# A change to a kernel

A Trainium2 kernel in Tile. Each change is traced through the code before it is run; then its result is given, and at the end why.

## The inputs

From the reference program:

~~~python
kernel_name = 'mk_sandwich_d2_jaxref_r4_1eff1b'
~~~

The reference program's inputs, by name, type and shape:

~~~text
L0_attn_x: float32 [8, 1024, 256]
L0_attn_Wq1: float32 [256, 256]
L0_attn_Wq2: float32 [256, 256]
L0_attn_Wk1: float32 [256, 256]
L0_attn_Wk2: float32 [256, 256]
L0_attn_Wv: float32 [256, 512]
L0_attn_Wo: float32 [512, 256]
L0_attn_lq1: float32 [16, 16]
L0_attn_lk1: float32 [16, 16]
L0_attn_lq2: float32 [16, 16]
L0_attn_lk2: float32 [16, 16]
L0_ffn_W1: float32 [1024, 256]
L0_ffn_b1: float32 [1024]
L0_ffn_W2: float32 [256, 1024]
L0_ffn_b2: float32 [256]
L1_attn_W1: float32 [256, 512]
L1_attn_b1: float32 [512]
L1_attn_W2: float32 [256, 256]
L1_attn_b2: float32 [256]
L1_attn_conv_shared_weight: float32 [16, 15]
L1_ffn_gate_w: float32 [16, 256]
L1_ffn_gate_b: float32 [16]
L1_ffn_We1: float32 [16, 256, 128]
L1_ffn_be1: float32 [16, 128]
L1_ffn_We2: float32 [16, 128, 256]
L1_ffn_be2: float32 [16, 256]
L1_ffn_We3: float32 [16, 256, 128]
L1_ffn_be3: float32 [16, 128]
L1_ffn_ws1: float32 [256, 256]
L1_ffn_bs1: float32 [256]
L1_ffn_ws2: float32 [256, 256]
L1_ffn_bs2: float32 [256]
L1_ffn_ws3: float32 [256, 256]
L1_ffn_bs3: float32 [256]
~~~

## The kernel

This version passes the check below. Parts that the changes do not touch are left out, as marked.

~~~python
import math
from contextlib import ExitStack
import concourse.bass as bass
import concourse.tile as tile
from concourse import mybir
from concourse.bass import ds
from concourse.masks import make_causal_mask, make_identity
from concourse._compat import with_exitstack
F32 = mybir.dt.float32
BF16 = mybir.dt.bfloat16
F32R = mybir.dt.float32r
I32 = mybir.dt.int32
# ... lines 13 to 15 left out
AX = mybir.AxisListType
PSUM = bass.MemoryType.PSUM
P = 128
# ... lines 19 to 31 left out
):
    nc = tc.nc
    B, T, D = x.shape
    NB = T // P
    ND = D // P
    H, HD = lq1.shape
# ... lines 38 to 42 left out
    TAPS = cw.shape[1]
    PAD = TAPS // 2
    E = gate_w.shape[0]
    NG = 4
    TG = 512
    GB = TG // P
    NGRP = T // TG
    const = ctx.enter_context(tc.tile_pool(name="const", bufs=1))
    small = ctx.enter_context(tc.tile_pool(name="small", bufs=3))
    dram = ctx.enter_context(tc.tile_pool(name="dram", bufs=1, space=bass.MemoryType.DRAM))
    x1 = dram.tile([B, T, D], F32, name="x1")
    f1d = dram.tile([P, ND, FF], F32, name="f1d")
    f2d = dram.tile([P, NF, D], F32, name="f2d")
    wall = dram.tile([E, P, 3 * D + 2], F32, name="wall")
    zd = dram.tile([B * T, D], F32, name="zd")
    xnd = [dram.tile([2 * T, D], F32, name=f"xnd{g}") for g in range(B // 2)]
    yd = [dram.tile([4 * T + (E - 1) * P, D], F32, name=f"yd{k}") for k in range(2)]
# ... lines 60 to 62 left out
    nc.vector.tensor_copy(ident16, ident)
    causal = const.tile([P, P], F32, name="causal")
    make_causal_mask(nc, causal, mask_val=NEG)
    causal16 = const.tile([P, P], BF16, name="causal16")
    nc.vector.tensor_copy(causal16, causal)
    ones = const.tile([P, P], F32, name="ones")
# ... lines 69 to 74 stand in the diff
        rstd = small.tile([P, n], F32, tag=f"rstd{tag}", name="rstd")
        nc.gpsimd.tensor_tensor(rstd, ve, nhalf[:, :n], ALU.pow)
        return rstd
    def ln_transposed(xb, n0, dst, c0, work, psum, xn_tag="xn", psum_tag="pt", xn_bufs=None):
        st = small.tile([P, GB, 6], F32, tag="lnst", name="lnst")
        mv = small.tile([P, GB, 2], F32, tag="lnmv", name="lnmv")
        for n in range(GB):
            nc.vector.bn_stats(st[:, n, :], xb[:, n0 + n, :])
        for n in range(GB):
            nc.vector.bn_aggr(mv[:, n, :], st[:, n, :])
        rstd = inv_std(mv[:, :, 1], GB, "ln")
        xn = work.tile([P, GB, D], F32, tag=xn_tag, name="xn", bufs=xn_bufs)
        for n in range(GB):
            nc.vector.tensor_scalar(
                xn[:, n, :], xb[:, n0 + n, :], mv[:, n, 0:1], rstd[:, n : n + 1],
                ALU.subtract, ALU.mult,
            )
        for dc in range(ND):
            pt = psum.tile([P, TG], F32, tag=psum_tag, name="pt")
            for n in range(GB):
                nc.tensor.transpose(
                    pt[:, n * P : (n + 1) * P], xn[:, n, dc * P : (dc + 1) * P], ident
                )
            if dc % 2 == 0:
                nc.scalar.copy(dst[:, dc, c0 : c0 + TG], pt)
            else:
                nc.vector.tensor_copy(dst[:, dc, c0 : c0 + TG], pt)
    def ln_halves(xb, n0, hi, lo, work, psum):
        st = small.tile([P, GB, 6], F32, tag="lnst", name="lnst")
        mv = small.tile([P, GB, 2], F32, tag="lnmv", name="lnmv")
# ... lines 105 to 108 left out
        rstd = inv_std(mv[:, :, 1], GB, "ln")
        xn = work.tile([P, GB, D], F32, tag="xn", name="xn")
# ... lines 111 to 115 left out
        for dc in range(ND):
            pt = psum.tile([P, TG], F32, tag="pt", name="pt")
# ... lines 118 to 123 left out
    def add_normed(y, xs, work, store=None):
        st = small.tile([P, 6], F32, tag="arst", name="arst")
        nc.vector.bn_stats(st, y)
        mv = small.tile([P, 2], F32, tag="armv", name="armv")
        nc.vector.bn_aggr(mv, st)
        rstd = inv_std(mv[:, 1:2], 1, "ar")
        yn = work.tile([P, D], F32, tag="yn", name="yn")
        nc.vector.tensor_scalar(yn, y, mv[:, 0:1], rstd, ALU.subtract, ALU.mult)
        nc.gpsimd.tensor_tensor(xs, xs, yn, ALU.add)
        if store is not None:
            nc.sync.dma_start(store, xs)
    nrow = NF + C1.shape[1] // P + 2 * E + 2 * (ws1.shape[1] // P)
    biasT = const.tile([P, nrow], F32, name="biasT")
    col = {}
    with ExitStack() as L:
        wp = L.enter_context(tc.tile_pool(name="attn_w", bufs=1))
        p1 = L.enter_context(tc.tile_pool(name="attn_1", bufs=1))
        p2 = L.enter_context(tc.tile_pool(name="attn_2", bufs=2))
# ... lines 142 to 145 left out
        NQ = H // 2
# ... lines 147 to 151 left out
        scale = 1.0 / math.sqrt(HD)
# ... lines 153 to 167 left out
        for dc in range(ND):
# ... lines 169 to 197 left out
        def bias_columns():
# ... lines 199 to 211 left out
            pt = pm_tile("pt")
            nc.tensor.transpose(pt[:, :nrow], rows, ident[:nrow, :nrow])
            nc.vector.tensor_copy(biasT, pt[:, :nrow])
        now, waiting, count = [0], [], [0]
        def lazily(fn, columns, first, due):
            count[0] += 1
            waiting.append((now[0] + due, count[0], now[0] + first, columns, fn))
        def catch_up(room):
            for item in sorted(waiting):
                due, _, first, columns, fn = item
                if first <= now[0] and (due <= now[0] or columns <= room):
                    waiting.remove(item)
# ... lines 224 to 226 left out
        def ln_group(b, g):
# ... lines 228 to 231 left out
            st = small.tile([P, GB, 6], F32, tag="lnst", name="lnst")
            mv = small.tile([P, GB, 2], F32, tag="lnmv", name="lnmv")
            rstd = []
# ... lines 235 to 251 left out
            xnT = p2.tile([P, ND, TG], F32, tag="xnT", bufs=4, name="xnT")
            xnTs[b, g] = xnT
            for dc in range(ND):
                pt = pm_tile("pt")
# ... lines 256 to 261 left out
        def values(b, n):
            V = p2.tile([P, H, VD], F32, tag="V", bufs=16, name="V")
            pv = pm_tile("pv")
            for dc in range(ND):
                nc.tensor.matmul(
                    pv, xnTs[b, n // GB][:, dc, (n % GB) * P : (n % GB + 1) * P],
                    WV[:, dc, :, :].rearrange("p h v -> p (h v)"),
                    start=(dc == 0), stop=(dc == ND - 1),
                )
            nc.scalar.copy(V.rearrange("p h v -> p (h v)"), pv)
            nc.gpsimd.memset(V[:, :, VC:VD], 1.0)
            Vs[b, n] = V
            yield
        compact = {}
        def queries_keys(b, a):
# ... lines 277 to 279 left out
            for g in range(NGRP):
                w = TG // 2 if g == 0 else TG
                for W, C in ((WK, KC), (WQ, QC)):
                    raw = p2.tile([P, TG], F32, tag="raw", bufs=1, name="raw")
# ... lines 284 to 314 left out
        def max_rows(b, c):
# ... lines 316 to 321 left out
            pt = pm_tile("pt")
# ... lines 323 to 327 left out
            M = p2.tile([P, T], F32R, tag="M", name="M")
            for m in range(4):
                for s in range(2):
                    r0 = (2 * m + s) * NB
# ... lines 332 to 363 left out
                pt = pm_tile("pt")
# ... lines 365 to 386 left out
            mv = small.tile([P, 2], F32, tag="armv", name="armv")
            rstd = []
            def stats():
                st = small.tile([P, 6], F32, tag="arst", name="arst")
# ... lines 391 to 394 left out
            def add():
                nc.vector.tensor_scalar(y, y, mv[:, 0:1], rstd[0], ALU.subtract, ALU.mult)
                nc.gpsimd.tensor_tensor(xr, xr, y, ALU.add)
                nc.sync.dma_start(x1[b, i * P : (i + 1) * P, :], xr)
            lazily(stats, 600, 1, 3)
            yield
        def ternary(W, dst, tag):
# ... lines 402 to 404 left out
            hs = small.tile([P, 1], F32, tag=f"ths{tag}", bufs=1, name="tern_hs")
# ... lines 406 to 431 left out
            def signs(n):
                w = load(n)
                lo = p2.tile([P, 2 * P], F32, tag="tlo", bufs=1, name="tern_lo")
                wt = p2.tile([P, 2 * P], F32, tag="tt", bufs=1, name="tern_t")
# ... lines 436 to 440 left out
            wt = signs(0)
            yield
            for n, (r, c) in enumerate(src):
                pt = pm_tile("pt")
# ... lines 445 to 451 left out
                if n + 1 < len(src):
                    wt = signs(n + 1)
# ... lines 454 to 473 left out
        NS_ = len(blocks)
# ... lines 475 to 481 left out
        def max_scores(u):
            b, c = order[u // NS_]
            i, k0, w = units[u % NS_]
            Q, KH, KL = quads[b, c][:3]
# ... lines 486 to 512 left out
        def exponentials(t):
            b, c = order[t // NS_]
            g, kb = blocks[t % NS_]
            Q, KH, KL, M = quads[b, c]
# ... lines 517 to 546 left out
        def products(t, es):
# ... lines 548 to 550 left out
            last = GB * (g + 1) - 1
            if kb == 0:
                accs[t // NS_, g] = ps_v.tile([P, TG], F32, tag="acc", name="acc")
            acc = accs[t // NS_, g]
# ... lines 555 to 564 left out
        def combine(n, g):
# ... lines 566 to 569 left out
            pt = pm_tile("pt")
# ... lines 571 to 603 left out
        for b in range(B):
            n0 = b * NQ
# ... lines 606 to 632 left out
        for k, (W, dst) in enumerate(((F1, f1d), (F2, f2d))):
            spread(later(ternary, W, dst, k), free[18 * k : 18 * k + 18])
        total = NQT * NS_
        with tc.manual_schedule():
# ... lines 637 to 639 left out
            while t <= max(plan) or waiting:
# ... lines 641 to 654 left out
    xpool = ctx.enter_context(tc.tile_pool(name="x", bufs=1))
    X = []
    for b in range(B):
        xb = xpool.tile([P, NB, D], F32, tag=f"x{b}", name=f"x{b}")
        X.append(xb)
    def load_x(b):
        half = NB // 2
        for h in range(2):
            nc.scalar.dma_start(
                X[b][:, h * half : (h + 1) * half, :],
                x1[b, h * half * P : (h + 1) * half * P, :].rearrange("(n p) d -> p n d", p=P),
            )
    load_x(0)
    lw = ctx.enter_context(tc.tile_pool(name="late_w", bufs=1))
    FB2 = lw.tile([P, D], F32, name="FB2")
    nc.sync.dma_start(FB2, fb2.partition_broadcast(P))
    C1s = lw.tile([P, ND, 2 * D], F32, name="C1s")
# ... lines 672 to 684 stand in the diff
    S2 = lw.tile([P, NS, D], F32, name="S2")
    EB2 = lw.tile([E + 1, D], F32, name="EB2")
    GBs = lw.tile([P, E], F32, name="GBs")
    gw = lw.tile([E, D], F32, name="gw")
    gwT = lw.tile([P, ND, E], F32, name="gwT")
    def load_experts():
# ... lines 691 to 695 left out
        nc.gpsimd.dma_start(GBs, gate_b.partition_broadcast(P))
        nc.gpsimd.dma_start(gw, gate_w)
    with ExitStack() as L:
        p1 = L.enter_context(tc.tile_pool(name="ffn_1", bufs=1))
        p2 = L.enter_context(tc.tile_pool(name="ffn_2", bufs=2))
        p3 = L.enter_context(tc.tile_pool(name="ffn_3", bufs=3))
        ps_t = L.enter_context(tc.tile_pool(name="fps_t", bufs=2, space=PSUM))
        ps_h = L.enter_context(tc.tile_pool(name="fps_h", bufs=2, space=PSUM))
        ps_y = L.enter_context(tc.tile_pool(name="fps_y", bufs=2, space=PSUM))
        F1T = p1.tile([P, ND, FF], F32R, name="F1T")
# ... lines 706 to 710 left out
        for b in range(B):
            if b == 1:
                load_experts()
            for g in range(NGRP):
# ... lines 715 to 717 left out
                py = [ps_y.tile([P, 2, D], F32, tag=f"py{j}", name="py") for j in range(2)]
                for f in range(NF):
                    ph = ps_h.tile([P, TG], F32, tag="ph", name="ph")
                    for dc in range(ND):
                        for half in (xh, xl):
                            nc.tensor.matmul(
                                ph, F1T[:, dc, f * P : (f + 1) * P], half[:, dc, :],
                                start=(dc == 0 and half is xh),
                                stop=(dc == ND - 1 and half is xl),
                            )
                    fb = biasT[:, col["f1"] + f : col["f1"] + f + 1]
                    gl = p2.tile([P, TG], F32, tag="gl", name="gl")
                    nc.scalar.activation(gl, ph, AF.Gelu, bias=fb, scale=1.0)
                    hh = p3.tile([P, TG], F32R, tag="hh", name="hh")
                    nc.scalar.activation(hh, ph, AF.Gelu, bias=fb, scale=1.0)
                    hl = p3.tile([P, TG], F32R, tag="hl", name="hl")
                    nc.vector.tensor_tensor(hl, gl, hh.bitcast(F32), ALU.subtract)
                    for n in range(GB):
                        for half in (hh, hl):
                            nc.tensor.matmul(
                                py[n // 2][:, n % 2, :],
                                half[:, n * P : (n + 1) * P], F2T[:, f, :],
                                start=(f == 0 and n % 2 == 0 and half is hh),
                                stop=(f == NF - 1 and half is hl),
                                skip_group_check=True,
                            )
                for n in range(GB):
                    y = p2.tile([P, D], F32, tag="y", name="y")
# ... lines 746 to 817 stand in the diff
        LT = 2 * NT // P + E - 1
        EG = E // NG
        pt = ps_t.tile([P, TG], F32, tag="pt", name="pt")
        for dc in range(ND):
            nc.tensor.transpose(
                pt[:, dc * E : (dc + 1) * E], gw[:, dc * P : (dc + 1) * P], ident[:E, :E]
            )
        nc.vector.tensor_copy(gwT.rearrange("p c e -> p (c e)"), pt[:, : ND * E])
        tri = p1.tile([P, NG, NG], F32, name="tri")
# ... lines 827 to 829 left out
        rev = p1.tile([P, E], F32, name="rev")
        for e in range(E):
            nc.vector.memset(rev[:, e : e + 1], float(E - e))
        ahead = p1.tile([P, P], F32, name="ahead")
        nc.gpsimd.affine_select(
            out=ahead, in_=ones, compare_op=ALU.is_gt, fill=0.0, base=0,
            pattern=[[1, P]], channel_multiplier=-1,
        )
        def ramp(n, step, base, each, name):
            i = p1.tile([P, n], I32, name=f"{name}_i")
            nc.gpsimd.iota(i, pattern=[[step, n]], base=base, channel_multiplier=each)
            f = p1.tile([P, n], F32, name=name)
            nc.vector.tensor_copy(f, i)
            return f
        cols = ramp(P, 1, 0, 0, "cols")
        rows128 = ramp(NGB, P, 0, 0, "rows128")
# ... lines 846 to 894 stand in the diff
                    nc.tensor.matmul(
                        pl[:, n * E : (n + 1) * E],
                        xnT[:, dc, n * P : (n + 1) * P], gwT[:, dc, :],
                        start=(dc == 0), stop=(dc == ND - 1),
                    )
            lg = pl[:, : GB * E].rearrange("p (n e) -> p n e", e=E)
            def t(shape, tag):
                return p2.tile(shape, F32, tag=f"g_{tag}", name=f"g_{tag}")
            nm = t([P, GB], "nm")
            nc.vector.tensor_reduce(nm, lg, AX.X, ALU.max, negate=True)
            orig = t([P, GB, E], "orig")
            nc.vector.tensor_tensor(orig, lg, bc(nm, E), ALU.add)
            nc.scalar.activation(orig, orig, AF.Exp)
            yield
            hs = [None] * NS
            hs[0] = shared(xnT, 0)
            sm = t([P, GB], "sm")
            nc.vector.tensor_reduce(sm, orig, AX.X, ALU.add)
            rs = t([P, GB], "rs")
            nc.vector.reciprocal(rs, sm)
# ... lines 915 to 921 left out
            hi, lo = t([P, GB, E // 2], "hi"), t([P, GB, E // 2], "lo")
# ... lines 923 to 933 left out
            sg = gs.unsqueeze(3).to_broadcast([P, GB, NG, NG])
# ... lines 935 to 949 left out
            for r in range(2):
# ... lines 951 to 957 left out
                nc.vector.tensor_reduce(mx, pr, AX.X, ALU.max)
                nc.vector.tensor_tensor(pr, pr, bc(mx, E), ALU.is_equal)
                if r == 0:
                    nc.vector.scalar_tensor_tensor(sc, pr, NEG, sc, ALU.mult, ALU.add)
                yield
            p0, p1_ = (G["pick"][r][:, s * GB : (s + 1) * GB, :] for r in range(2))
            both = G["M"][:, s * GB : (s + 1) * GB, :]
            nc.vector.tensor_tensor(both, p0, p1_, ALU.add)
            cb = t([P, GB, E + 1], "cb")
            nc.vector.memset(cb[:, :, E : E + 1], 1.0)
            nc.vector.tensor_tensor(cb[:, :, :E], both, orig, ALU.mult)
            wp = t([P, GB, E], "wp")
            for r, pr in enumerate((p0, p1_)):
                nc.vector.tensor_tensor(wp, pr, orig, ALU.mult)
                nc.vector.tensor_reduce(
                    G["w"][r][:, s * GB : (s + 1) * GB], wp, AX.X, ALU.add
                )
            yield
            yield
# ... lines 977 to 983 stand in the diff
                tok = slice(n * P, (n + 1) * P)
                py = ps_y.tile([P, 512], F32, tag="py", name="py")
                for j in range(NS):
                    nc.tensor.matmul(
# ... lines 988 to 994 stand in the diff
                if n % 2 == 1:
                    yield
        def shared(xnT, j):
            ps = []
            for W in (S1, S3):
                ph = ps_h.tile([P, TG], F32, tag="ph", name="ph")
                for dc in range(ND):
                    nc.tensor.matmul(
                        ph, W[:, dc, j * P : (j + 1) * P], xnT[:, dc, :],
                        start=(dc == 0), stop=(dc == ND - 1),
# ... lines 1005 to 1013 stand in the diff
            return hT
        def route(g, G):
            M = G["M"]
            def t(shape, tag, dt=F32):
                pool = p1 if dt == F32 else p2
                return pool.tile(shape, dt, tag=f"r_{tag}", name=f"r_{tag}")
            pr = ps_h.tile([P, 2, NGB * E], F32, tag="ph", name="pr")
            mf = M.rearrange("p n e -> p (n e)")
            nc.tensor.matmul(pr[:, 0, :], ones, mf, start=True, stop=True)
            nc.tensor.matmul(pr[:, 1, :], ahead, mf, start=True, stop=True)
            tot, run = t([P, NGB, E], "tot"), t([P, NGB, E], "run")
            nc.scalar.copy(tot, pr[:, 0, :].rearrange("p (n e) -> p n e", e=E))
# ... lines 1026 to 1032 stand in the diff
            yield
            cmp = t([P, E, NGB], "cmp")
            nc.vector.tensor_tensor(
                cmp, a[:, NGB - 1, :].unsqueeze(2).to_broadcast([P, E, NGB]),
                rows128.unsqueeze(1).to_broadcast([P, E, NGB]), ALU.is_gt,
            )
            nt = t([P, E], "nt")
            nc.vector.tensor_reduce(nt, cmp, AX.X, ALU.add)
            e, d = nt, 1
            while d < E:
                n = t([P, E], f"tiles{d}")
                nc.vector.tensor_copy(n[:, :d], e[:, :d])
# ... lines 1045 to 1057 stand in the diff
            nc.vector.tensor_tensor(nt, e, nt, ALU.subtract)
            nc.vector.tensor_scalar_mul(nt, nt, float(P))
            nc.vector.tensor_tensor(run, a, tot, ALU.subtract)
            nc.vector.tensor_tensor(
                run, run, nt.unsqueeze(1).to_broadcast([P, NGB, E]), ALU.add
            )
            nc.vector.tensor_tensor(
                run, run, pr[:, 1, :].rearrange("p (n e) -> p n e", e=E), ALU.add
            )
            yield
            pos = t([P, 2, NGB], "pos")
            for r in range(2):
                nc.vector.tensor_tensor(tot, G["pick"][r], run, ALU.mult)
                nc.vector.tensor_reduce(pos[:, r, :], tot, AX.X, ALU.add)
            G["pos"] = t([P, 2, NGB], "posu", U32)
            nc.vector.tensor_copy(G["pos"], pos)
            yield
            ipos, ilo = t([P, 2 * NGB], "ipos", I32), t([P, 2 * NGB], "ilo", I32)
            nc.vector.tensor_copy(ipos, pos.rearrange("p r n -> p (r n)"))
            hi, lo = t([P, 2 * NGB], "rhi"), t([P, 2 * NGB], "rlo")
            nc.vector.tensor_scalar(ilo, ipos, P - 1, None, ALU.bitwise_and)
            nc.vector.tensor_copy(lo, ilo)
            nc.vector.tensor_tensor(hi, pos.rearrange("p r n -> p (r n)"), lo, ALU.subtract)
# ... lines 1081 to 1087 stand in the diff
                    A, cols.unsqueeze(1).to_broadcast([P, k8, P]),
                    bc(lo[:, k0 : k0 + k8], P), ALU.is_equal,
                )
                yield
                C = p2.tile([P, k8, LT], F32, tag="r_C", name="r_C")
                nc.vector.tensor_tensor(
                    C, cols[:, :LT].unsqueeze(1).to_broadcast([P, k8, LT]),
                    bc(hi[:, k0 : k0 + k8], LT), ALU.is_equal,
                )
                m0 = k0 % NGB
                nc.vector.tensor_tensor(C, C, bc(number[:, m0 : m0 + k8], LT), ALU.mult)
                for k in range(k8):
                    nc.tensor.matmul(
                        pi[:, :LT], A[:, k, :], C[:, k, :],
                        start=(k0 + k == 0), stop=(k0 + k == 2 * NGB - 1),
                    )
                yield
            G["token"] = t([P, LT], "token", U32)
            nc.vector.tensor_copy(G["token"], pi[:, :LT])
# ... lines 1107 to 1119 stand in the diff
        def turn(g, i):
            xs = tiles[g, i][0]
            pt = ps_t.tile([P, TG], F32, tag="pt", name="pt")
            for dc in range(ND):
# ... lines 1124 to 1130 stand in the diff
            xT, wt = tiles[g, i]
            ph = ps_h.tile([P, 2, D], F32, tag="ph", name="ph")
            for m in range(2):
                for dc in range(ND):
                    k = (m * ND + dc) * P
                    nc.tensor.matmul(
# ... lines 1137 to 1145 stand in the diff
            tiles[g, i][0] = hT
        def outer(g, i):
            hT, wt = tiles.pop((g, i))
            py = ps_y.tile([P, 512], F32, tag="py", name="py")
            nc.tensor.matmul(py[:, :D], hT, wt[:, 2 * D : 3 * D], start=True, stop=True)
            y = p1.tile([P, D], F32, tag="ty", bufs=3, name="ty")
            nc.scalar.copy(y, py[:, :D])
            nc.scalar.dma_start(yd[g % 2][i * P : (i + 1) * P, :], y)
        def collect(g, n, last):
# ... lines 1155 to 1161 stand in the diff
                    bounds_check=LT * P - 1, oob_is_err=False,
                )
                rows.append(y)
            z = p1.tile([P, D], F32, tag="gz", bufs=3, name="gz")
            t0 = (g * NGB + n) * P
            nc.sync.dma_start(z, zd[t0 : t0 + P, :])
            yield
            for r in range(2):
                nc.vector.scalar_tensor_tensor(
                    z, rows[r], G["w"][r][:, n : n + 1], z, ALU.mult, ALU.add
                )
            st = small.tile([P, 6], F32, tag="arst", name="arst")
            nc.vector.bn_stats(st, z)
            mv = small.tile([P, 2], F32, tag="armv", name="armv")
            nc.vector.bn_aggr(mv, st)
            rstd = inv_std(mv[:, 1:2], 1, "ar")
            yield
            nc.vector.tensor_scalar(z, z, mv[:, 0:1], rstd, ALU.subtract, ALU.mult)
            b, nb = divmod(g * NGB + n, NB)
            xs = X[b][:, nb, :]
            (nc.vector if last else nc.gpsimd).tensor_tensor(xs, xs, z, ALU.add)
            nc.sync.dma_start(out[b, nb * P : (nb + 1) * P, :], xs)
        def collected(g, last=False):
            its = [collect(g, n, last) for n in range(NGB)]
            for k in range(NGB + 2):
                for n in (k - 2, k - 1, k):
                    if 0 <= n < NGB:
                        next(its[n], None)
                yield
# ... lines 1191 to 1220 stand in the diff
    'L0_ffn_W1', 'L0_ffn_b1', 'L0_ffn_W2', 'L0_ffn_b2',
    'L1_attn_W1', 'L1_attn_b1', 'L1_attn_W2', 'L1_attn_b2', 'L1_attn_conv_shared_weight',
    'L1_ffn_gate_w', 'L1_ffn_gate_b', 'L1_ffn_We1', 'L1_ffn_be1', 'L1_ffn_We2', 'L1_ffn_be2',
    'L1_ffn_We3', 'L1_ffn_be3', 'L1_ffn_ws1', 'L1_ffn_bs1', 'L1_ffn_ws2', 'L1_ffn_bs2',
    'L1_ffn_ws3', 'L1_ffn_bs3',
]
def _build(inputs):
# ... lines 1228 to 1230 left out
    from concourse import mybir as _mybir
    nc = _bacc.Bacc("TRN2", target_bir_lowering=False, num_devices=1)
    arrays, args = {}, []
    for name in _INS:
        a = _np.ascontiguousarray(inputs[name])
        arrays[f"in_{name}_dram"] = a
        args.append(
            nc.dram_tensor(
                f"in_{name}_dram", a.shape, _mybir.dt.from_np(a.dtype), kind="ExternalInput"
            ).ap()
        )
    shape = arrays["in_L0_attn_x_dram"].shape
# ... lines 1243 to 1255 left out
~~~

## The check

Each version is built for the chip and then run in the instruction-level simulator with its race detector on. The run must end, and the outputs must be finite and agree with the reference within bounds. A version can fail by a data race, a semaphore race, a deadlock, NaN or inf, wrong values, a read of memory that it has not written, or a refusal by the build. The simulator fills memory that was never written with NaN and refuses most reads of bytes that still belong to an earlier tile. Tile gives a tile its slot at its first write; tiles of one tag take their slots in the order in which the code first writes them, while other ready work may be reordered; a deadlock over slots is found when the kernel is built.

## Change 1, to the kernel above

~~~diff
--- before.py
+++ after.py
@@ -69,6 +69,31 @@
     nc.vector.memset(ones, 1.0)
     nhalf = const.tile([P, H], F32, name="nhalf")
     nc.vector.memset(nhalf, -0.5)
+    NH = cw.shape[0]
+    WB = 2 * P
+    skew_rows = dram.tile([NH, P * WB], F32, name="skew")
+    skewed = bass.AP(
+        tensor=skew_rows.tensor, offset=skew_rows.offset + P - 1,
+        ap=[[WB - 1, P], [P * WB, NH], [1, P]],
+    )
+    with tc.tile_pool(name="filters", bufs=1) as fp:
+        fw = fp.tile([NH, TAPS], F32, name="fw")
+        nc.sync.dma_start(fw, cw)
+        fm = fp.tile([NH, 1], F32, name="fm")
+        nc.vector.tensor_reduce(fm, fw, AX.X, ALU.max, negate=True)
+        fs = fp.tile([NH, 1], F32, name="fs")
+        nc.scalar.activation(fw, fw, AF.Exp, bias=fm, scale=1.0)
+        nc.vector.tensor_reduce(fs, fw, AX.X, ALU.add)
+        nc.vector.reciprocal(fs, fs)
+        fg = fp.tile([NH, WB], F32, name="fg")
+        nc.vector.memset(fg, 0.0)
+        for k in range(TAPS):
+            c = P - 1 + PAD - k
+            nc.vector.tensor_scalar(fg[:, c : c + 1], fw[:, k : k + 1], fs, None, ALU.mult)
+        nc.sync.dma_start(
+            skew_rows.rearrange("h (p w) -> h p w", w=WB),
+            fg.unsqueeze(1).to_broadcast([NH, P, WB]),
+        )
     def inv_std(var, n, tag):
         ve = small.tile([P, n], F32, tag=f"ve{tag}", name="ve")
         nc.gpsimd.tensor_scalar(ve, var, EPS, 1.0, ALU.add, ALU.mult)
@@ -672,13 +697,23 @@
     nc.sync.dma_start(C1s, C1.rearrange("(c p) e -> p c e", p=P))
     C2s = lw.tile([P, ND, D], F32, name="C2s")
     nc.sync.dma_start(C2s, C2.rearrange("(c p) e -> p c e", p=P))
-    CB2 = lw.tile([P, D], F32, name="CB2")
-    nc.sync.dma_start(CB2, cb2.partition_broadcast(P))
-    filt = lw.tile([P, ND, TAPS], F32, name="filt")
-    rep = D // cw.shape[0]
-    for h in range(cw.shape[0]):
-        ac, r0 = divmod(h * rep, P)
-        nc.sync.dma_start(filt[r0 : r0 + rep, ac, :], cw[h].partition_broadcast(rep))
+    band = lw.tile([P, cw.shape[0], P], F32, name="band")
+    nc.sync.dma_start(band, skewed)
+    ones_r2 = lw.tile([2, P], F32R, name="ones_r2")
+    nc.vector.tensor_copy(ones_r2, ones[:2, :])
+    CB1r = lw.tile([2, 2 * D], F32R, name="CB1r")
+    CB2r = lw.tile([2, D], F32R, name="CB2r")
+    for k, (bias, r) in enumerate(((cb1, CB1r), (cb2, CB2r))):
+        n = bias.shape[0]
+        with tc.tile_pool(name=f"bias{k}", bufs=1) as bp:
+            raw = bp.tile([1, n], F32, name="cbraw")
+            nc.sync.dma_start(raw, bias.rearrange("(o n) -> o n", o=1))
+            hi = bp.tile([1, n], F32R, name="cbhi")
+            nc.vector.tensor_copy(hi, raw)
+            lo = bp.tile([1, n], F32R, name="cblo")
+            nc.vector.tensor_tensor(lo, raw, hi.bitcast(F32), ALU.subtract)
+            nc.sync.dma_start(r[0:1, :].bitcast(F32), hi.bitcast(F32))
+            nc.sync.dma_start(r[1:2, :].bitcast(F32), lo.bitcast(F32))
     S1 = lw.tile([P, ND, ws1.shape[1]], F32, name="S1")
     S3 = lw.tile([P, ND, ws1.shape[1]], F32, name="S3")
     NS = ws2.shape[0] // P
@@ -746,72 +781,11 @@
                     nc.vector.tensor_add(y, py[n // 2][:, n % 2, :], FB2)
                     add_normed(y, X[b][:, g * GB + n, :], p2)
     with ExitStack() as L:
-        p1 = L.enter_context(tc.tile_pool(name="conv_1", bufs=1))
-        p2 = L.enter_context(tc.tile_pool(name="conv_2", bufs=2))
-        ps_t = L.enter_context(tc.tile_pool(name="cps_t", bufs=2, space=PSUM))
-        ps_h = L.enter_context(tc.tile_pool(name="cps_h", bufs=4, space=PSUM))
-        ps_y = L.enter_context(tc.tile_pool(name="cps_y", bufs=2, space=PSUM))
-        fm = p1.tile([P, ND], F32, name="fm")
-        nc.vector.tensor_reduce(fm, filt, AX.X, ALU.max)
-        nc.vector.tensor_tensor(
-            filt, filt, fm.unsqueeze(2).to_broadcast([P, ND, TAPS]), ALU.subtract
-        )
-        nc.scalar.activation(filt, filt, AF.Exp)
-        nc.vector.tensor_reduce(fm, filt, AX.X, ALU.add)
-        fr = p1.tile([P, ND], F32, name="fr")
-        nc.vector.reciprocal(fr, fm)
-        nc.vector.tensor_tensor(
-            filt, filt, fr.unsqueeze(2).to_broadcast([P, ND, TAPS]), ALU.mult
-        )
-        def cbias(e):
-            return biasT[:, col["c1"] + e : col["c1"] + e + 1]
-        for b in range(B):
-            xc = p2.tile([P, ND, T + 2 * PAD], F32, tag="xc", name="xc")
-            nc.gpsimd.memset(xc[:, :, :PAD], 0.0)
-            nc.gpsimd.memset(xc[:, :, PAD + T :], 0.0)
-            for g in range(NGRP):
-                xnT = p2.tile([P, ND, TG], F32, tag="xnT", name="xnT")
-                ln_transposed(X[b], g * GB, xnT, 0, p2, ps_t)
-                for a in range(ND):
-                    halves = []
-                    for e in (ND + a, a):
-                        ph = ps_h.tile([P, TG], F32, tag="ph", name="ph")
-                        for dc in range(ND):
-                            nc.tensor.matmul(
-                                ph, C1s[:, dc, e * P : (e + 1) * P], xnT[:, dc, :],
-                                start=(dc == 0), stop=(dc == ND - 1),
-                            )
-                        halves.append(ph)
-                    sg = p2.tile([P, TG], F32, tag="sg", name="sg")
-                    nc.scalar.activation(sg, halves[0], AF.Sigmoid, bias=cbias(ND + a), scale=1.0)
-                    nc.vector.scalar_tensor_tensor(
-                        xc[:, a, PAD + g * TG : PAD + (g + 1) * TG],
-                        halves[1], cbias(a), sg, ALU.add, ALU.mult,
-                    )
-            acc = p2.tile([P, ND, T], F32, tag="acc", name="acc")
-            for a in range(ND):
-                nc.vector.tensor_scalar_mul(acc[:, a, :], xc[:, a, 0:T], filt[:, a, 0:1])
-                for k in range(1, TAPS):
-                    nc.vector.scalar_tensor_tensor(
-                        acc[:, a, :], xc[:, a, k : k + T], filt[:, a, k : k + 1], acc[:, a, :],
-                        ALU.mult, ALU.add,
-                    )
-            for n in range(NB):
-                py = ps_y.tile([P, 512], F32, tag="py", name="py")
-                for a in range(ND):
-                    nc.tensor.matmul(
-                        py[:, :D], acc[:, a, n * P : (n + 1) * P], C2s[:, a, :],
-                        start=(a == 0), stop=(a == ND - 1),
-                    )
-                y = p2.tile([P, D], F32, tag="y", name="y")
-                nc.vector.tensor_add(y, py[:, :D], CB2)
-                add_normed(y, X[b][:, n, :], p2)
-    with ExitStack() as L:
-        p1 = L.enter_context(tc.tile_pool(name="moe_1", bufs=1))
-        p2 = L.enter_context(tc.tile_pool(name="moe_2", bufs=2))
-        ps_t = L.enter_context(tc.tile_pool(name="mps_t", bufs=2, space=PSUM))
-        ps_h = L.enter_context(tc.tile_pool(name="mps_h", bufs=3, space=PSUM))
-        ps_y = L.enter_context(tc.tile_pool(name="mps_y", bufs=3, space=PSUM))
+        p1 = L.enter_context(tc.tile_pool(name="last_1", bufs=1))
+        p2 = L.enter_context(tc.tile_pool(name="last_2", bufs=2))
+        ps_t = L.enter_context(tc.tile_pool(name="lps_t", bufs=2, space=PSUM))
+        ps_h = L.enter_context(tc.tile_pool(name="lps_h", bufs=3, space=PSUM))
+        ps_y = L.enter_context(tc.tile_pool(name="lps_y", bufs=3, space=PSUM))
         NT = 2 * T
         NGB = NT // P
         NGT = B * T // NT
@@ -846,49 +820,156 @@
         number = ramp(NGB, P, 0, 1, "number")
         def bc(a, n):
             return a.unsqueeze(2).to_broadcast([P, a.shape[1], n])
-        groups = {}
-        def gate(g):
-            G = groups[g] = {
-                "pick": [p2.tile([P, NGB, E], F32, tag=f"pick{r}", name="pick") for r in range(2)],
-                "w": [
-                    p2.tile([P, NGB], F32, tag=f"w{r}", bufs=3, name="w") for r in range(2)
-                ],
-                "M": p2.tile([P, NGB, E], F32, tag="M", name="M"),
-            }
-            for s in range(NGB // GB):
-                yield from gate_part(g, G, s)
-            yield from route(g, G)
-        def gate_part(g, G, s):
-            n0 = g * NGB + s * GB
-            b, nb = divmod(n0, NB)
-            xb = X[b]
+        def layer_stats(xb, n0):
             st = small.tile([P, GB, 6], F32, tag="lnst", name="lnst")
             mv = small.tile([P, GB, 2], F32, tag="lnmv", name="lnmv")
             for n in range(GB):
-                nc.vector.bn_stats(st[:, n, :], xb[:, nb + n, :])
+                nc.vector.bn_stats(st[:, n, :], xb[:, n0 + n, :])
             for n in range(GB):
                 nc.vector.bn_aggr(mv[:, n, :], st[:, n, :])
-            rstd = inv_std(mv[:, :, 1], GB, "ln")
-            yield
+            return mv, inv_std(mv[:, :, 1], GB, "ln")
+        def layer_norm(xb, n0, mv, rstd):
             xn = p2.tile([P, GB, D], F32, tag="xn", name="xn")
             for n in range(GB):
                 nc.vector.tensor_scalar(
-                    xn[:, n, :], xb[:, nb + n, :], mv[:, n, 0:1], rstd[:, n : n + 1],
+                    xn[:, n, :], xb[:, n0 + n, :], mv[:, n, 0:1], rstd[:, n : n + 1],
                     ALU.subtract, ALU.mult,
                 )
-            nc.sync.dma_start(
-                xnd[g][s * TG : (s + 1) * TG, :].rearrange("(n p) d -> p n d", p=P), xn
-            )
-            yield
-            xnT = p2.tile([P, ND, TG], F32, tag="xnT", name="xnT")
+            return xn
+        def turned(xn, dst):
             for dc in range(ND):
                 pt = ps_t.tile([P, TG], F32, tag="pt", name="pt")
                 for n in range(GB):
                     nc.tensor.transpose(
                         pt[:, n * P : (n + 1) * P], xn[:, n, dc * P : (dc + 1) * P], ident
                     )
-                nc.scalar.copy(xnT[:, dc, :], pt)
-                yield
+                nc.scalar.copy(dst[:, dc, :], pt)
+                yield
+        normed = {}
+        def conv_norm(b):
+            xnT = normed[b] = p2.tile([P, ND, T], F32, tag="cxT", name="cxT")
+            for g in range(NGRP):
+                mv, rstd = layer_stats(X[b], g * GB)
+                yield
+                xn = layer_norm(X[b], g * GB, mv, rstd)
+                yield
+                yield from turned(xn, xnT[:, :, g * TG : (g + 1) * TG])
+        inner_ = P - 2 * PAD
+        windows = []
+        while not windows or windows[-1][2] < T:
+            o0 = windows[-1][2] if windows else 0
+            i0 = min(max(0, o0 - PAD), T - P)
+            windows.append((i0, o0, T if i0 == T - P else i0 + P - PAD))
+        gated = [p1.tile([P, D // 32, 4, 16], F32, name=f"gated{k}") for k in range(3)]
+        for t_ in gated:
+            nc.gpsimd.memset(t_, 0.0)
+        def conv(b, after):
+            xnT = normed.pop(b)
+            cT = p1.tile([P, ND, T], F32, tag="cT", name="cT")
+            NW = len(windows)
+            ys = {}
+            def gate_columns(w):
+                i0 = windows[w][0]
+                ph = ps_h.tile([P, 2, D], F32, tag="ph", name="ph")
+                pf = ph.rearrange("p s d -> p (s d)")
+                for dc in range(ND):
+                    nc.tensor.matmul(
+                        pf, xnT[:, dc, i0 : i0 + P], C1s[:, dc, :], start=(dc == 0), stop=False
+                    )
+                nc.tensor.matmul(pf, ones_r2, CB1r, start=False, stop=True)
+                sg = p2.tile([P, D], F32, tag="sg", name="sg")
+                nc.scalar.activation(sg, ph[:, 1, :], AF.Sigmoid)
+                nc.vector.tensor_tensor(
+                    gated[w % 3][:, :, 0::3, :],
+                    ph[:, 0, :].rearrange("p (q s c) -> p q s c", s=2, c=16),
+                    sg.rearrange("p (q s c) -> p q s c", s=2, c=16), ALU.mult,
+                )
+            def taps(w):
+                i0, o0, o1 = windows[w]
+                xg = gated[w % 3].rearrange("p q s c -> p q (s c)")
+                pc = ps_y.tile([P, ND, D], F32, tag="py", name="pc")
+                for a in range(ND):
+                    for i in range(2):
+                        for j in range(4):
+                            q = 4 * a + j
+                            nc.tensor.matmul(
+                                pc[32 * j : 32 * j + 32, a, : o1 - o0],
+                                xg[:, q, 32 * i : 32 * i + 32],
+                                band[:, 2 * q + i, o0 - i0 : o1 - i0],
+                                start=(i == 0), stop=(i == 1),
+                            )
+                nc.scalar.copy(cT[:, :, o0:o1], pc[:, :, : o1 - o0])
+            def project_(n):
+                py = ps_y.tile([P, 512], F32, tag="py", name="py")
+                for a in range(ND):
+                    nc.tensor.matmul(
+                        py[:, :D], cT[:, a, n * P : (n + 1) * P], C2s[:, a, :],
+                        start=(a == 0), stop=False,
+                    )
+                nc.tensor.matmul(py[:, :D], ones_r2, CB2r, start=False, stop=True)
+                y = p1.tile([P, D], F32, tag="cy", bufs=3, name="cy")
+                nc.scalar.copy(y, py[:, :D])
+                ys[n] = [y]
+            def moments(n):
+                st = small.tile([P, 6], F32, tag="cvst", name="arst")
+                nc.vector.bn_stats(st, ys[n][0])
+                mv = small.tile([P, 2], F32, tag="cvmv", name="armv")
+                nc.vector.bn_aggr(mv, st)
+                ys[n] += [mv, inv_std(mv[:, 1:2], 1, "cv")]
+            def add(n):
+                y, mv, rstd = ys.pop(n)
+                nc.vector.tensor_scalar(y, y, mv[:, 0:1], rstd, ALU.subtract, ALU.mult)
+                nc.gpsimd.tensor_tensor(X[b][:, n, :], X[b][:, n, :], y, ALU.add)
+            ready = [
+                [n for n in range(NB) if (windows[w - 1][2] if w else 0) < (n + 1) * P <= windows[w][2]]
+                for w in range(NW)
+            ]
+            queue = []
+            for k in range(NW + 6):
+                if k < NW:
+                    gate_columns(k)
+                next(after, None)
+                yield
+                if 0 <= k - 2 < NW:
+                    taps(k - 2)
+                for it in list(queue):
+                    it[1] += 1
+                    (moments if it[1] == 1 else add)(it[0])
+                    if it[1] == 2:
+                        queue.remove(it)
+                if 0 <= k - 3 < NW:
+                    for n in ready[k - 3]:
+                        project_(n)
+                        queue.append([n, 0])
+                yield
+            assert not queue
+        groups = {}
+        def gates(b):
+            g = b * T // NT
+            if b * T % NT == 0:
+                new_group(g)
+            for s in range(NGRP):
+                yield from gate_part(g, groups[g], (b * T % NT) // TG + s)
+        def new_group(g):
+            groups[g] = {
+                "pick": [p2.tile([P, NGB, E], F32, tag=f"pick{r}", name="pick") for r in range(2)],
+                "w": [
+                    p2.tile([P, NGB], F32, tag=f"w{r}", bufs=3, name="w") for r in range(2)
+                ],
+                "M": p1.tile([P, NGB, E], F32, tag="M", name="M"),
+            }
+        def gate_part(g, G, s):
+            n0 = g * NGB + s * GB
+            b, nb = divmod(n0, NB)
+            mv, rstd = layer_stats(X[b], nb)
+            yield
+            xn = layer_norm(X[b], nb, mv, rstd)
+            nc.sync.dma_start(
+                xnd[g][s * TG : (s + 1) * TG, :].rearrange("(n p) d -> p n d", p=P), xn
+            )
+            yield
+            xnT = p1.tile([P, ND, TG], F32, tag="xnT", name="xnT")
+            yield from turned(xn, xnT)
             pl = ps_t.tile([P, TG], F32, tag="pt", name="pl")
             for n in range(GB):
                 for dc in range(ND):
@@ -977,7 +1058,7 @@
             pc = ps_t.tile([P, TG], F32, tag="pt", name="pc")
             for n in range(GB):
                 nc.tensor.transpose(pc[: E + 1, n * P : (n + 1) * P], cb[:, n, :], ident)
-            cbT = p2.tile([E + 1, TG], F32, tag="cbT", name="cbT")
+            cbT = p1.tile([E + 1, TG], F32, tag="cbT", name="cbT")
             nc.scalar.copy(cbT, pc[: E + 1, :])
             yield
             for n in range(GB):
@@ -988,7 +1069,7 @@
                         py[:, :D], hs[j][:, tok], S2[:, j, :], start=(j == 0), stop=False
                     )
                 nc.tensor.matmul(py[:, :D], cbT[:, tok], EB2, start=False, stop=True)
-                z = p1.tile([P, D], F32, tag="z", bufs=3, name="z")
+                z = p1.tile([P, D], F32, tag="z", bufs=2, name="z")
                 nc.scalar.copy(z, py[:, :D])
                 t0 = (g * NGB + s * GB + n) * P
                 nc.scalar.dma_start(zd[t0 : t0 + P, :], z)
@@ -1005,9 +1086,9 @@
                     )
                 ps.append(ph)
             b1, b3 = col["s1"] + j, col["s3"] + j
-            sl = p2.tile([P, TG], F32, tag="sl", name="sl")
+            sl = p1.tile([P, TG], F32, tag="sl", name="sl")
             nc.scalar.activation(sl, ps[0], AF.Silu, bias=biasT[:, b1 : b1 + 1], scale=1.0)
-            hT = p2.tile([P, TG], F32, tag=f"hs{j}", name="hs")
+            hT = p1.tile([P, TG], F32, tag=f"hs{j}", name="hs")
             nc.vector.scalar_tensor_tensor(
                 hT, ps[1], biasT[:, b3 : b3 + 1], sl, ALU.add, ALU.mult
             )
@@ -1026,7 +1107,7 @@
             yield
             a, d = tot, 1
             while d < NGB:
-                n = t([P, NGB, E], f"sum{d}")
+                n = t([P, NGB, E], "sum0" if d in (1, 4) else "sum1")
                 nc.vector.tensor_copy(n[:, :d, :], a[:, :d, :])
                 nc.vector.tensor_tensor(n[:, d:, :], a[:, d:, :], a[:, : NGB - d, :], ALU.add)
                 a, d = n, 2 * d
@@ -1045,13 +1126,14 @@
                 nc.vector.tensor_tensor(n[:, d:], e[:, d:], e[:, : E - d], ALU.add)
                 e, d = n, 2 * d
             yield
-            tc_ = t([P, LT, E], "tc")
-            nc.vector.tensor_tensor(
-                tc_, cols[:, :LT].unsqueeze(2).to_broadcast([P, LT, E]),
-                e.unsqueeze(1).to_broadcast([P, LT, E]), ALU.is_ge,
-            )
             te = t([P, LT], "te")
-            nc.vector.tensor_reduce(te, tc_, AX.X, ALU.add)
+            for i0 in range(0, LT, NGB):
+                n = min(NGB, LT - i0)
+                nc.vector.tensor_tensor(
+                    cmp[:, :n, :], cols[:, i0 : i0 + n].unsqueeze(2).to_broadcast([P, n, E]),
+                    e.unsqueeze(1).to_broadcast([P, n, E]), ALU.is_ge,
+                )
+                nc.vector.tensor_reduce(te[:, i0 : i0 + n], cmp[:, :n, :], AX.X, ALU.add)
             G["expert"] = t([P, LT], "expert", I32)
             nc.vector.tensor_scalar(G["expert"], te, float(E - 1), None, ALU.min)
             yield
@@ -1081,7 +1163,7 @@
             nc.vector.tensor_scalar_mul(hi, hi, 1.0 / P)
             yield
             pi = ps_y.tile([P, 512], F32, tag="py", name="pi")
-            k8 = 8
+            k8 = 4
             for k0 in range(0, 2 * NGB, k8):
                 A = p2.tile([P, k8, P], F32, tag="r_A", name="r_A")
                 nc.vector.tensor_tensor(
@@ -1107,13 +1189,13 @@
         tiles = {}
         def fetch(g, i):
             G = groups[g]
-            xs = p1.tile([P, D], F32, tag="xs", bufs=6, name="xs")
+            xs = p1.tile([P, D], F32, tag="xs", bufs=4, name="xs")
             nc.gpsimd.indirect_dma_start(
                 out=xs, out_offset=None, in_=xnd[g],
                 in_offset=bass.IndirectOffsetOnAxis(ap=G["token"][:, i : i + 1], axis=0),
                 bounds_check=NT - 1, oob_is_err=False,
             )
-            wt = p1.tile([P, wall.shape[2]], F32, tag="wt", bufs=6, name="wt")
+            wt = p1.tile([P, wall.shape[2]], F32, tag="wt", bufs=4, name="wt")
             e = nc.sync.value_load(G["expert"][0:1, i : i + 1], min_val=0, max_val=E - 1)
             nc.sync.dma_start(wt, wall[ds(e, 1), :, :].rearrange("o p f -> p (o f)"))
             tiles[g, i] = [xs, wt]
@@ -1124,7 +1206,7 @@
                 nc.tensor.transpose(
                     pt[:, dc * P : (dc + 1) * P], xs[:, dc * P : (dc + 1) * P], ident
                 )
-            xT = p1.tile([P, D], F32, tag="xT", bufs=3, name="xT")
+            xT = p1.tile([P, D], F32, tag="xT", bufs=2, name="xT")
             nc.scalar.copy(xT, pt[:, :D])
             tiles[g, i][0] = xT
         def inner(g, i):
@@ -1137,9 +1219,9 @@
                         ph[:, m, :P], wt[:, k : k + P], xT[:, dc * P : (dc + 1) * P],
                         start=(dc == 0), stop=(dc == ND - 1),
                     )
-            sl = p1.tile([P, P], F32, tag="tsl", bufs=3, name="tsl")
+            sl = p1.tile([P, P], F32, tag="tsl", bufs=2, name="tsl")
             nc.scalar.activation(sl, ph[:, 0, :P], AF.Silu, bias=wt[:, 3 * D : 3 * D + 1], scale=1.0)
-            hT = p1.tile([P, P], F32, tag="thT", bufs=3, name="thT")
+            hT = p1.tile([P, P], F32, tag="thT", bufs=2, name="thT")
             nc.vector.scalar_tensor_tensor(
                 hT, ph[:, 1, :P], wt[:, 3 * D + 1 : 3 * D + 2], sl, ALU.add, ALU.mult
             )
@@ -1155,7 +1237,7 @@
             G = groups[g]
             rows = []
             for r in range(2):
-                y = p1.tile([P, D], F32, tag=f"gy{r}", bufs=3, name="gy")
+                y = p1.tile([P, D], F32, tag=f"gy{r}", bufs=2, name="gy")
                 nc.gpsimd.indirect_dma_start(
                     out=y, out_offset=None, in_=yd[g % 2],
                     in_offset=bass.IndirectOffsetOnAxis(ap=G["pos"][:, r, n : n + 1], axis=0),
@@ -1191,30 +1273,57 @@
         def finish(it):
             for _ in it:
                 pass
+        def routed(g):
+            yield from route(g, groups[g])
+            ahead_ = 3
+            for i in range(ahead_):
+                fetch(g, i)
+                yield
+            for i in range(-2, LT):
+                if 0 <= i < LT - ahead_:
+                    fetch(g, i + ahead_)
+                if i + 2 < LT:
+                    turn(g, i + 2)
+                if 0 <= i + 1 < LT:
+                    inner(g, i + 1)
+                if i >= 0:
+                    outer(g, i)
+                yield
+        def weave(*streams):
+            todo = [[0, n, it] for it, n in streams]
+            while todo:
+                s = min(todo, key=lambda s: s[0] / s[1])
+                s[0] += 1
+                if next(s[2], todo) is todo or s[0] == s[1]:
+                    todo.remove(s)
+        NEVER = iter(())
         with tc.manual_schedule():
-            finish(gate(0))
-            FETCH = 4
-            for g in range(NGT):
-                for i in range(FETCH):
-                    fetch(g, i)
-                nxt = gate(g + 1) if g + 1 < NGT else iter(())
-                prev = collected(g - 1) if g > 0 else iter(())
-                for i in range(-2, LT):
-                    if FETCH <= i + FETCH < LT and i >= 0:
-                        fetch(g, i + FETCH)
-                    if i + 2 < LT:
-                        turn(g, i + 2)
-                    if 0 <= i + 1 < LT:
-                        inner(g, i + 1)
-                    if i >= 0:
-                        outer(g, i)
-                    for _ in range(2 if i % 4 else 1):
-                        next(nxt, None)
-                    if i >= 6 and i % 2 == 0:
-                        next(prev, None)
-                finish(nxt)
-                finish(prev)
-            finish(collected(NGT - 1, last=True))
+            for _ in conv_norm(0):
+                pass
+            rt, per = {}, 2 * len(windows) + 12
+            for b in range(B + 1):
+                streams = []
+                after = conv_norm(b + 1) if b + 1 < B else NEVER
+                if b < B:
+                    streams.append((conv(b, after), per))
+                if b > 0:
+                    streams.append((gates(b - 1), 34))
+                if b >= 3:
+                    g = (b - 3) // 2
+                    if b % 2 == 1:
+                        rt[g] = routed(g)
+                    streams.append((rt[g], 38))
+                if b >= 5 and b % 2 == 1:
+                    streams.append((collected((b - 5) // 2), NGB + 2))
+                weave(*streams)
+                for _ in after:
+                    pass
+            for it in rt.values():
+                for _ in it:
+                    pass
+            weave((routed(NGT - 1), 76), (collected(NGT - 2), NGB + 2))
+            for _ in collected(NGT - 1, last=True):
+                pass
 _INS = [
     'L0_attn_x', 'L0_attn_Wq1', 'L0_attn_Wq2', 'L0_attn_Wk1', 'L0_attn_Wk2', 'L0_attn_Wv',
     'L0_attn_Wo', 'L0_attn_lq1', 'L0_attn_lk1', 'L0_attn_lq2', 'L0_attn_lk2',
~~~

### Trace

1. Hunks in order.
   - Head: DRAM tile `skew_rows`, the hand-made AP `skewed`, and pool "filters" (`fw`, `fm`, `fs`, `fg`).
   - Late weights: `filt` and `CB2` go; `band`, `ones_r2`, `CB1r`, `CB2r` and pools `bias0`/`bias1` arrive.
   - The conv block goes. One block "last" has PSUM 2+3+3 = 8 banks.
   - New `layer_stats`, `layer_norm`, `turned`, `conv_norm`, `conv`, `gates`, `new_group`.
   - `M`, `xnT`, `cbT`, `sl`, `hs{j}` move to p1 with one slot; `z`, `xs`, `wt`, `xT`, `tsl`, `thT`, `gy` get fewer.
   - `sum{d}` becomes two tags, `tc_` becomes pieces of `cmp`, `k8` becomes 4.
   - The driver becomes `routed` and `weave`.

2. Sizes. `ph` is `[P, 2, D]` in one bank, so D = 256 and ND = 2. `band[:, 2 * q + i, ...]` with q up to 7 needs NH = 16, and `gated` hardcodes 16 channels per head, which agrees with D / NH. `cmp` used as `[P, n, E]` needs NGB = E; E = 16 from `gate_w`, hence T = 1024, NB = 8, NT = 2048, NGB = 16, LT = 32+15 = 47.

3. Does `skewed` stay in bounds and select the right taps? Its largest index in row h is 127 + 255*127 + 127 = 32639, below 32768. For [p, m], 127+255p+m = 256p + (127-p+m), and 127-p+m lies in 0..254, so w = 127-p+m. `c = P - 1 + PAD - k` then gives p = m-PAD+k. The old code multiplied `xc[:, a, k : k + T]`, padded by PAD, with tap k: the same sum. All of `fg` is memset before the tap columns. `fm` is the negated maximum and serves as the Exp bias, so the softmax is right.

4. Is the DRAM read ordered after the write? The read names `tensor=skew_rows.tensor`, the tile's own tensor, so tracking by tensor sees write then read. A tracker that needed the tile object would miss it; the printed lines do not show such a case. The source broadcast of `fg` repeats only a source, which is allowed.

5. Windows. w=0: (0, 0, 128-PAD). w=1: o0 = 128-PAD, i0 = 128-2PAD, o1 = 256-3PAD, so o0-i0 = PAD on the left and PAD inputs remain on the right. Last: i0 = 896, o1 = 1024, with o0-i0 at least PAD; missing inputs beyond T are zeros. `ready`: each window advances by less than 128, so at most one n per window, and each n occurs once. `project_` runs a trip after the covering `taps`.

6. `taps` in PSUM. `pc` is 2*256*4 = 2048 bytes, one bank. Order for a=0: i=0, j=0..3 with start, then i=1, j=0..3. Could a start clear a neighbour's open group? Trainium skill, PSUM page: the clear covers the bank times the written quadrants, and each j owns one quadrant. The a=1 start clears bits of finished a=0 columns but not data. Output partitions 32j with M=32 match the column-tile rule. The head pair sits in slots 0 and 3 (`0::3`), with zeros from `memset(t_, 0.0)` in slots 1 and 2: i=0 fills rows 0-15 and i=1 adds rows 16-31. The copy reads only written columns.

7. `gated` reuse: trip k writes k%3 and `taps(k-2)` reads (k-2)%3. Trip k overwrites k-3, read at trip k-1. The names differ per k, as with `xnd`, so no slot is shared. The multiply has one PSUM input and three free dimensions.

8. Biases. `hi` and `lo` are made on partition 0, and DMA places `lo` on partition 1, so no engine starts at partition 1. Both DMAs are bitcast to F32 on each side, so there is no cast on the sync queue. The K=2 matmul of ones adds hi+lo. A build check that an F32R operand be written as F32R would look at these DMAs; the rounding was done by the copy and subtract, but the last writer is F32. The loading lines for `F1T` are left out, so this remains a small doubt.

9. Conv slots. `cy`: trip k adds n-2, takes moments of n-1, then projects: at most three live, of 3. `cxT`: b and b+1 in 2 slots. `cT`, one slot: the next first write follows all projections of b. `conv` yields 2*(NW+6), equal to `per`; `conv_norm` needs 8 calls, which `next(after, None)` gives it inside `conv`.

10. `M` with one slot: `M(g+1)` is written during b = 2g+3, when `routed(g)` starts. Is it written before `route(g)` reads? `weave` gives each stream its first step at ratio 0; route's first step issues both matmuls on `mf` before its first yield, while `gates` first only takes statistics. The read precedes. `pick` (2) and `w` (3): `w(g)` is read at 2g+5 beside `w(g+2)`, three live. `posu` (2): g is read at 2g+5 while g+1 is written.

11. Fetch depth. At i, `fetch(i+3)` runs with `wt` i, i+1, i+2 live: exactly 4. `xT`: i+2 and i+1 live, 2. `thT`: i+1 and i, 2. `gy`: k-1 is consumed before k is loaded. `xn` (2): gates and conv_norm hold one each, and `turned` ends each hold within two steps.

12. PSUM across yields: `pr` holds one `ph` slot while `shared` takes two, total 3. `pi` holds one `py`, and the others use one at a time. `lg` feeds `nm` and `orig` before the yield.

13. Tags `sum0`/`sum1`: d=1 sum0, d=2 sum1, d=4 sum0 (the old one last read at d=2), d=8 sum1 reading sum0. No tile waits on itself. `cmp` pieces: i0 = 0, 16, 32 with n = 16, 16, 15, covering 47; the `nt` reduction has read it first.

14. Budgets, since `weave` drops a stream at its count. Route yields 7 + 8*2 = 23, then 3 + 49: 75, within 38+38 = 76. `collected` needs 18 = NGB+2. `gates` has 34 = 2*17: 12 yields per part are printed and the rest fall in lines left out, so up to five more fit. With more, z stores would be lost; this cannot be closed here.

15. Batch order. `gates(b-1)` follows `conv(b-1)`; `routed(g)` at 2g+3 follows `gates(2g+1)` at 2g+2. `yd[g % 2]` is read at 2g+5 and rewritten at 2g+7. The last group is routed after the loop and collected last. All of `rt` is exhausted before it.

16. Space: `band` adds 8 KiB to the late weights, also live in the FFN block; many last-block buffers shrink. The total cannot be formed from the printed lines.

17. Weighing: no printed line yields a fault, and tight counts (4 `wt`, 76 steps, 2 `xT`) meet exactly. The riskiest new access is the read through `skewed`, closed by `tensor=skew_rows.tensor` and the bound 32639. Remaining doubts are space, the F32R writer and the gates budget. The forecast is a pass.

Verdict before the run: it passes the check (chance of passing: 77 in 100).

### Result

The version passed the check. It also gave the right result on a Trainium2 chip.

## Why change 1 passed

A near version deadlocked:

~~~text
DeadlockException: Deadlock detected!
Tile wt_48810 (needed by I-48820, InstDMACopy from kernel.py::1200) is waiting for a slot of tag 'wt' (without tag= or offset=, a tile's tag is its name) of pool 'last_1' (bufs=4); all of that tag's slots are held by wt_47626, wt_47660, wt_47694, wt_48746.
Tile xT_48957 (needed by I-48958, InstTensorCopy from kernel.py::1210) is waiting for a slot of tag 'xT' (without tag= or offset=, a tile's tag is its name) of pool 'last_1' (bufs=2); all of that tag's slots are held by xT_47708, xT_48928.
If the tiles on a line above must be live at the same time, raise bufs= for their tag or give some of them another tag.
[cut]
~~~

From that version to this one:

~~~diff
--- before.py
+++ after.py
@@ -912,9 +912,9 @@
                 ys[n] = [y]
             def moments(n):
-                st = small.tile([P, 6], F32, tag="arst", name="arst")
+                st = small.tile([P, 6], F32, tag="cvst", name="arst")
                 nc.vector.bn_stats(st, ys[n][0])
-                mv = small.tile([P, 2], F32, tag="armv", name="armv")
+                mv = small.tile([P, 2], F32, tag="cvmv", name="armv")
                 nc.vector.bn_aggr(mv, st)
-                ys[n] += [mv, inv_std(mv[:, 1:2], 1, "ar")]
+                ys[n] += [mv, inv_std(mv[:, 1:2], 1, "cv")]
             def add(n):
                 y, mv, rstd = ys.pop(n)
@@ -1313,5 +1313,5 @@
                     if b % 2 == 1:
                         rt[g] = routed(g)
-                    streams.append((rt[g], 34))
+                    streams.append((rt[g], 38))
                 if b >= 5 and b % 2 == 1:
                     streams.append((collected((b - 5) // 2), NGB + 2))
@@ -1322,5 +1322,5 @@
                 for _ in it:
                     pass
-            weave((routed(NGT - 1), 68), (collected(NGT - 2), NGB + 2))
+            weave((routed(NGT - 1), 76), (collected(NGT - 2), NGB + 2))
             for _ in collected(NGT - 1, last=True):
                 pass
~~~

The weak place is the fixed step count given to each `weave` stream: `s[0] == s[1]` drops a generator even if it is unfinished. `routed` yields 23 times in `route` (7 plus 8 trips of 2), 3 times for the first fetches, and 49 times for `range(-2, LT)` with LT = 47. That makes 75. `streams.append((rt[g], 38))` runs twice per group, 76 calls, so the group ends before the next one starts.

The near version gave 34 twice, 68 calls. The generator then stopped after i = 39, with `wt` of tiles 40, 41 and 42 still needed and `xT` of tile 41 written but unread. Its remaining 7 trips were issued only by the `rt.values()` loop at the end. The next `routed` had one free `wt` slot. The message shows just that: three older holders (`wt_47626`, `wt_47660`, `wt_47694`), one new (`wt_48746`), and `wt_48810` waiting; `xT_47708` is old beside `xT_48928`. The deciding rule is in the code and message: a slot is freed only by the tile's last use, here issued after the waiter.

The final weave's 68 would likewise drop 7 trips, with nothing resuming them, before `collected(NGT - 1, last=True)` (not run).

The trace in hindsight. The forecast was right. Step 14 decided it: 75 yields within 38+38 = 76. Step 11 supplies the other half, exactly 4 `wt` live, which leaves no slot for a carried-over group. Step 14 did not say what a short budget does to `routed`; it named only lost z stores for `gates`. The pass settles step 16's space total, step 8's build doubt over the F32R writer, and, as far as outputs show, the `gates` budget that rested on left-out lines. The chip run gives the right result as well.

To carry over. When generators that hold pool slots across yields are interleaved under fixed step counts, count every yield of each against its total budget. Then check that none is left suspended with live tiles when the next user of the same tags starts.
